# A change to a kernel

A Trainium2 kernel in raw Bass. Each change is traced through the code before it is run; then its result is given, and at the end why.

## The reference

~~~python
import numpy as np
import jax
import jax.numpy as jnp
def _softmax(x, axis=-1):
    return jax.nn.softmax(x, axis=axis)
def _gelu(x):
    return jax.nn.gelu(x, approximate=True)
def _silu(x):
    return jax.nn.silu(x)
def _sigmoid(x):
    return jax.nn.sigmoid(x)
def _layernorm(x, axis=-1, eps=1e-05):
    m = jnp.mean(x, axis=axis, keepdims=True)
    v = jnp.var(x, axis=axis, keepdims=True)
    return (x - m) / jnp.sqrt(v + eps)
def _scatter_add(tgt, idx, src, axis=0):
    return tgt.at[idx].add(src)
def _segment_sum(src, seg, n):
    return jax.ops.segment_sum(src, seg, n)
kernel_name = 'mk_xattn_ffn_d1_seqx_r4_a0ad05'
def setup_inputs(seed: int=0):
    np.random.seed(seed)
    _w = jnp.asarray
    def _rec_inputs():
        import jax
        import jax.numpy as jnp
        _rk = jax.random.key(seed)
        x = -0.0002928 + 1 * jax.random.normal(jax.random.fold_in(_rk, 1), (4, 1024, 256), jnp.float32)
        _lenS = 1024 - jax.random.randint(jax.random.fold_in(_rk, 7), (4,), 0, max(1, 1024 // 4) + 1, jnp.int32)
        _lenS2 = 77 - jax.random.randint(jax.random.fold_in(_rk, 8), (4,), 0, max(1, 77 // 4) + 1, jnp.int32)
        _ctx_1024P = jax.random.normal(jax.random.fold_in(_rk, 11), (4, 16, 256), jnp.float32)
        _ctx_1024c = jax.random.dirichlet(jax.random.fold_in(_rk, 511), 0.3 * jnp.ones((16,), jnp.float32), (4, 77))
        _ctx_1024t = jnp.einsum('bsk,bkd->bsd', _ctx_1024c, _ctx_1024P)
        _ctx_1024t = _ctx_1024t * jax.lax.rsqrt(jnp.mean(jnp.square(_ctx_1024t)) + 1e-12) * 0.953939
        ctx_1024 = 0.000227908 + 0.99994 * (_ctx_1024t + 0.3 * jax.random.normal(jax.random.fold_in(_rk, 611), (4, 77, 256), jnp.float32))
        return (x, ctx_1024)
    x, ctx_1024 = _rec_inputs()
    def _L0_xattn_setup():
        import jax, jax.numpy as jnp
        import numpy as np
        HEADS = 16
        key = jax.random.key(seed)
        ks = jax.random.split(key, 6)
        b, n, m, dim = (2, 512, 128, 256)
        s = dim ** (-0.5)
        return {'x': jax.random.normal(ks[0], (b, n, dim), jnp.float32), 'mem': jax.random.normal(ks[1], (b, m, dim), jnp.float32), 'Wq': jax.random.normal(ks[2], (dim, dim), jnp.float32) * s, 'Wkv': jax.random.normal(ks[3], (dim, 2 * dim), jnp.float32) * s, 'Wout': jax.random.normal(ks[4], (dim, dim), jnp.float32) * s, 'bout': jnp.zeros((dim,), jnp.float32)}
    _L0_xattn_all = _L0_xattn_setup()
    _L0_xattn_in = {k: v for k, v in _L0_xattn_all.items() if k in ('Wq', 'Wkv', 'Wout', 'bout')}
    del _L0_xattn_all
    def _L0_ffn_setup():
        import jax, jax.numpy as jnp
        import numpy as np
        B, S, N_EMBD = (4, 1024, 256)
        HIDDEN = 4 * N_EMBD
        M_BITS_FC = 3
        M_BITS_PROJ = 3
        BLOCK_K = 32
        def block_quant(v, m_bits, bk):
            *lead, K = v.shape
            vb = v.reshape(*lead, K // bk, bk)
            amax = jnp.max(jnp.abs(vb), axis=-1, keepdims=True)
            tiny = jnp.asarray(2.0 ** (-126), v.dtype)
            e = jnp.floor(jnp.log2(jnp.maximum(amax, tiny)))
            scale = jnp.exp2(e - m_bits)
            q = jnp.round(vb / scale) * scale
            q = vb + jax.lax.stop_gradient(q - vb)
            return q.reshape(v.shape)
        def lowprec_linear(x, w, b, m_bits, bk):
            xq = block_quant(x, m_bits, bk)
            wq = block_quant(w, m_bits, bk)
            return jnp.einsum('bsk,nk->bsn', xq, wq) + b
        key = jax.random.key(seed)
        k0, k1, k2 = jax.random.split(key, 3)
        x = jax.random.normal(k0, (B, S, N_EMBD), jnp.float32)
        w_fc = jax.random.normal(k1, (HIDDEN, N_EMBD), jnp.float32) * (1.0 / np.sqrt(N_EMBD))
        b_fc = jnp.zeros((HIDDEN,), jnp.float32)
        w_proj = jax.random.normal(k2, (N_EMBD, HIDDEN), jnp.float32) * (1.0 / np.sqrt(HIDDEN))
        b_proj = jnp.zeros((N_EMBD,), jnp.float32)
        return {'x': x, 'w_fc': w_fc, 'b_fc': b_fc, 'w_proj': w_proj, 'b_proj': b_proj}
    _L0_ffn_all = _L0_ffn_setup()
    _L0_ffn_in = {k: v for k, v in _L0_ffn_all.items() if k in ('w_fc', 'b_fc', 'w_proj', 'b_proj')}
    del _L0_ffn_all
    return {'x': x, 'ctx_1024': ctx_1024, 'L0_xattn_Wq': _L0_xattn_in['Wq'], 'L0_xattn_Wkv': _L0_xattn_in['Wkv'], 'L0_xattn_Wout': _L0_xattn_in['Wout'], 'L0_xattn_bout': _L0_xattn_in['bout'], 'L0_ffn_w_fc': _L0_ffn_in['w_fc'], 'L0_ffn_b_fc': _L0_ffn_in['b_fc'], 'L0_ffn_w_proj': _L0_ffn_in['w_proj'], 'L0_ffn_b_proj': _L0_ffn_in['b_proj']}
def reference(x, ctx_1024, L0_xattn_Wq, L0_xattn_Wkv, L0_xattn_Wout, L0_xattn_bout, L0_ffn_w_fc, L0_ffn_b_fc, L0_ffn_w_proj, L0_ffn_b_proj):
    import jax
    import jax.numpy as jnp
    def _L0_xattn_ref(x, mem, Wq, Wkv, Wout, bout):
        import jax, jax.numpy as jnp
        import numpy as np
        HEADS = 16
        b, n, dim = x.shape
        h = HEADS
        d = dim // h
        scale = d ** (-0.5)
        mem_len = mem.shape[1]
        q = x @ Wq
        xc = jnp.concatenate((mem, x), axis=1)
        kv = xc @ Wkv
        k, v = jnp.split(kv, 2, axis=-1)
        def to_heads(t):
            bb, nn, _ = t.shape
            return t.reshape(bb, nn, h, d).transpose(0, 2, 1, 3)
        q, k, v = (to_heads(q), to_heads(k), to_heads(v))
        dots = jnp.einsum('bhid,bhjd->bhij', q, k) * scale
        j = dots.shape[-1]
        i_idx = jnp.arange(n)[:, None]
        j_idx = jnp.arange(j)[None, :]
        mask = j_idx > i_idx + mem_len
        dots = jnp.where(mask[None, None], -jnp.inf, dots)
        attn = jax.nn.softmax(dots, axis=-1)
        out = jnp.einsum('bhij,bhjd->bhid', attn, v)
        out = out.transpose(0, 2, 1, 3).reshape(b, n, dim)
        return out @ Wout + bout
    def _L0_ffn_ref(x, w_fc, b_fc, w_proj, b_proj):
        import jax, jax.numpy as jnp
        import numpy as np
        B, S, N_EMBD = (4, 1024, 256)
        HIDDEN = 4 * N_EMBD
        M_BITS_FC = 3
        M_BITS_PROJ = 3
        BLOCK_K = 32
        def block_quant(v, m_bits, bk):
            *lead, K = v.shape
            vb = v.reshape(*lead, K // bk, bk)
            amax = jnp.max(jnp.abs(vb), axis=-1, keepdims=True)
            tiny = jnp.asarray(2.0 ** (-126), v.dtype)
            e = jnp.floor(jnp.log2(jnp.maximum(amax, tiny)))
            scale = jnp.exp2(e - m_bits)
            q = jnp.round(vb / scale) * scale
            q = vb + jax.lax.stop_gradient(q - vb)
            return q.reshape(v.shape)
        def lowprec_linear(x, w, b, m_bits, bk):
            xq = block_quant(x, m_bits, bk)
            wq = block_quant(w, m_bits, bk)
            return jnp.einsum('bsk,nk->bsn', xq, wq) + b
        h = lowprec_linear(x, w_fc, b_fc, M_BITS_FC, BLOCK_K)
        h = jax.nn.gelu(h, approximate=False)
        return lowprec_linear(h, w_proj, b_proj, M_BITS_PROJ, BLOCK_K)
    x = x + _L0_xattn_ref(_layernorm(x, axis=-1), ctx_1024, L0_xattn_Wq, L0_xattn_Wkv, L0_xattn_Wout, L0_xattn_bout)
    x = x + _L0_ffn_ref(_layernorm(x, axis=-1), L0_ffn_w_fc, L0_ffn_b_fc, L0_ffn_w_proj, L0_ffn_b_proj)
    return x
_drawn_inputs = setup_inputs
def setup_inputs(seed=0):
    import zlib
    import numpy as np
    out = dict(_drawn_inputs(seed))
    spreads = {'L0_xattn_bout': (0.0, 0.1), 'L0_ffn_b_fc': (0.0, 0.1), 'L0_ffn_b_proj': (0.0, 0.1)}
    factors = {}
    for name, (base, spread) in spreads.items():
        noise = np.random.default_rng([zlib.crc32(name.encode()), seed]).standard_normal(out[name].shape)
        drawn = base * np.exp(spread * noise) if base else spread * noise
        out[name] = jnp.asarray(drawn.astype(out[name].dtype))
    for name, factor in factors.items():
        out[name] = (out[name] * factor).astype(out[name].dtype)
    return out
~~~

## The kernel

This version passes the check below. Parts that the changes do not touch are left out, as marked.

~~~python
from contextlib import ExitStack
import concourse.bass as bass
from concourse import mybir
F32 = mybir.dt.float32
BF16 = mybir.dt.bfloat16
U32 = mybir.dt.uint32
I32 = mybir.dt.int32
ACT = mybir.ActivationFunctionType
ALU = mybir.AluOpType
AXX = mybir.AxisListType.X
P = 128
B, N, D = 4, 1024, 256
CTX = 77
HEADS, DH = 16, 16
HID = 4 * D
BLK = 32
MBITS = 3
EPS = 1e-5
TT = N // P
KT = -(-(CTX + N) // P)
KEYS = KT * P
KD = D // P
KH = HID // P
GH = 4
GROUPS = HEADS // GH
CHUNK = 512
CHUNKS = N // CHUNK
SUB = CHUNK // P
SLOTS = 6
Q_PART = (0, 1, 0, 1, 2, 0)
K_PART = (0, 0, 1, 1, 0, 2)
GUARD = SLOTS * DH
ROWS = GUARD + 3
HIDDEN_SCORE = -2.0 ** 126
RSQRT_SEED = float(0x5F3759DF)
ROUND = 1.5 * 2.0 ** (23 - MBITS)
SAFE = 40.0
SAFE_SQ = (SAFE / DH ** -0.5) ** 2
VW = DH + 1
# ... lines 40 to 57 left out
STEPS = chunk_steps()
NS = len(STEPS)
SLOT_N = GROUPS * NS
def diagonal(seg):
    t, first, n, _ = seg
    return max(min(P * t - CTX + P, first + n) - first, 0)
CUT_STEPS = [sum(any(diagonal(s) for s in segs) for _, segs in STEPS[:i]) for i in range(NS + 1)]
CHUNK_LAST = [max(i for i, (c, _) in enumerate(STEPS) if c == cc) for cc in range(CHUNKS)]
UNITS = 10
PIECE = (0, 2, 1, 3, 4)
K_COLS = [(0, 512), (512, 1024), (1024, KEYS)]
def plan():
    at = [[] for _ in range(SLOT_N)]
    at[0].append(("oTl", 0))
    for i in range(SUB):
        at[1 + i].append(("attT", SUB + i))
        at[2 + i].append(("wout", SUB + i))
    at[0].append(("x1b", 0))
    at[7].append(("ln2", 1))
    at[9].append(("x1b", 1))
    at[18].append(("q2", 1))
    for p, s in enumerate((3, 14, 25, 35)):
        for t in (2 * p, 2 * p + 1):
            at[s].append(("xqT", t))
            at[s + 1] += [("fc", 2 * t), ("fc", 2 * t + 1)]
        for d, item in ((2, ("hamax", 2 * p)), (3, ("hq", 2 * p)), (4, ("hamax", 2 * p + 1)), (5, ("hq", 2 * p + 1)),
                        (5, ("hT", 2 * p)), (6, ("proj", 2 * p)), (7, ("hT", 2 * p + 1)), (8, ("proj", 2 * p + 1))):
            at[s + d].append(item)
    at[14].append(("xres", 0))
    for i in range(SUB):
        at[42 + i // 2].append(("attT", i))
        at[43 + i // 2].append(("wout", i))
    at[45].append(("ln2", 0))
    at[47].append(("q2", 0))
    at[3].append(("ctxT", 0))
    at[1].append(("ln1", 0))
    at[5].append(("ln1", 1))
    for t in range(TT):
        at[4 + t if t < SUB else 5 + t].append(("xnT", t))
    for n, s in enumerate((13, 15, 17, 19, 21, 27, 29, 31, 33, 36)):
        at[s].append(("qk", n))
        at[s + 3].append(("norm", n))
    for t in range(KT):
        at[14 + 2 * t].append(("v", t))
    at[32] += [("vcopy", 0), ("vcopy", 1)]
    at[37].append(("vcopy", 2))
    at[SLOT_N - 1].append(("vcopy", 3))
    at[40].append(("over", 0))
    at[42].append(("flag", 0))
    for i in range(2):
        at[8 + 16 * i].append(("wquant", i))
        for n in range(4):
            at[12 + 16 * i + 2 * n].append(("wT", 4 * i + n))
    for g in range(GROUPS):
        for c in range(CHUNKS):
            s = NS * g + CHUNK_LAST[c] + 2
            if s < SLOT_N:
                at[s].append(("oT", CHUNKS * g + c))
    return at
def first_plan():
    items = [("ctxT", 0), ("ln1", 0), ("arrange", 0)] + [("xnT", t) for t in range(SUB)] + [("qk", 0), ("ln1", 1), ("qk", 1)]
    items += [("xnT", t) for t in range(SUB, TT)]
    for n in range(UNITS):
        if n >= 2:
            items.append(("qk", n))
        if n >= 1:
            items.append(("norm", n - 1))
        if n >= 2:
            items.append(("v", n - 2))
    items += [("v", KT - 1), ("norm", UNITS - 1)]
    return [items + [("over", 0), ("flag", 0)] + [("vcopy", g) for g in range(GROUPS)]]
def last_plan():
    def fc(t):
        return [("fc", 2 * t), ("fc", 2 * t + 1)]
    items = [("x1b", 0), ("xqT", 0), *fc(0), ("oTl", 0), ("xqT", 1), ("attT", 4), ("attT", 5), ("hamax", 0), ("wout", 4), *fc(1),
             ("hq", 0), ("wout", 5), ("attT", 6), ("attT", 7), ("xqT", 2), ("hamax", 1), ("hT", 0), ("wout", 6),
             ("wout", 7), *fc(2), ("hq", 1), ("proj", 0), ("ln2", 1), ("x1b", 1), ("xqT", 3), ("hT", 1), *fc(3), ("hamax", 2),
             ("proj", 1), ("hq", 2), ("q2", 1), ("hamax", 3), ("hT", 2), ("xqT", 4), *fc(4), ("proj", 2)]
    for t in range(3, TT):
        items.append(("hq", t))
        if t + 2 < TT:
            items.append(("xqT", t + 2))
        if t + 1 < TT:
            items.append(("hamax", t + 1))
        items.append(("hT", t))
        if t + 2 < TT:
            items += fc(t + 2)
        items.append(("proj", t))
    return [items]
PLAN = plan()
PLANS = {"pro": first_plan(), "epi": last_plan()}
STAGE = {k: "ffn" for k in ("oTl", "attT", "wout", "ln2", "q2", "x1b", "xqT", "fc", "hamax", "hq", "hT", "proj")}
STAGE.update({k: "prep" for k in ("ctxT", "ln1", "xnT", "qk", "norm", "v", "vcopy", "over", "flag")})
STAGE.update({k: "weights" for k in ("wquant", "wT")})
STAGE["oT"] = STAGE["xres"] = "att"
STAGE["arrange"] = "prep"
IN_BANK = ("attT", "wout", "xqT", "fc", "hT", "proj", "ctxT", "xnT", "qk", "norm", "v", "flag", "oT", "oTl", "wT")
NBANK = 3
BY_ACT = ("ctxT", "xnT", "v", "attT", "hT")
SECTIONS = {"pro": ("prep",), "first": ("att", "prep", "weights"), "loop": ("att", "ffn", "prep"),
            "last": ("att", "ffn"), "epi": ("ffn",)}
REPEAT = {"loop": B - 2}
def stage_of(item):
    kind, t = item
    if kind in ("attT", "wout") and t < SUB or kind in ("ln2", "q2") and t == 0:
        return "att"
    return STAGE[kind]
def slot_items(section, k):
    plan = PLANS.get(section, PLAN)
    return [it for it in plan[k] if stage_of(it) in SECTIONS[section]] if k < len(plan) else []
def bank_counts():
    where, base, step = {}, {}, {}
    total = [0] * NBANK
    for s in SECTIONS:
        items = [it for k in range(SLOT_N) for it in slot_items(s, k) if it[0] in IN_BANK]
        used = [0] * NBANK
        for n, it in enumerate(items):
            where[s, it] = (n % NBANK, used[n % NBANK])
            used[n % NBANK] += 1
        base[s], step[s] = list(total), used
        total = [a + REPEAT.get(s, 1) * u for a, u in zip(total, used)]
    return where, base, step
BANK_AT, BANK_BASE, BANK_STEP = bank_counts()
class Where:
    def __init__(self, section, att=None, it=0):
        self.section, self.it = section, it
        self.att = att
        self.ffn = B - 1 if section == "epi" else (None if att is None else att - 1)
        self.prep = 0 if section == "pro" else (None if att is None else att + 1)
    def batch(self, item):
        return self.att if stage_of(item) == "att" else self.ffn
    def bank(self, item):
        n, used = BANK_AT[self.section, item]
        return n, BANK_BASE[self.section][n] + used + self.it * BANK_STEP[self.section][n], \
            self.section == "pro" and used == 0
def build(nc, x, ctx_in, Wq, Wkv, Wout, bout, w_fc, b_fc, w_proj, b_proj, out):
    with ExitStack() as ctx:
        def sb(name, shape, dt=F32):
            return ctx.enter_context(nc.sbuf_tensor(name, shape, dt))
        def sem(name):
            return ctx.enter_context(nc.semaphore(name))
# ... lines 199 to 212 left out
        x_in = sb("x_in", [P, TT, D])
# ... lines 214 to 226 left out
        attT = sb("attT", [P, 2, KD, P])
        x_res = sb("x_res", [P, TT, D])
        x1 = sb("x1", [P, TT, D])
        xn2 = sb("xn2", [P, SUB, D])
        xq = sb("xq", [P, SUB, D], BF16)
        xqT = sb("xqT", [P, 2, KD, P], BF16)
        hid = sb("hid", [P, 2, HID])
        hq = sb("hq", [P, 2, HID], BF16)
        hT = sb("hT", [P, 2, KH, P], BF16)
# ... lines 236 to 244 left out
        over = sb("over", [2 * GH, KD], BF16)
# ... lines 246 to 254 left out
        amax = sb("amax", [P, 2048 // BLK])
        magic = sb("magic", [P, 2048 // BLK])
        psS = ctx.enter_context(nc.psum_tensor("psS", [P, 4, CHUNK], F32))
        psO = ctx.enter_context(nc.psum_tensor("psO", [P, CHUNK], F32))
        psD = [ctx.enter_context(nc.psum_tensor(f"psD{i}", [P, CHUNK], F32)) for i in range(NBANK)]
# ... lines 260 to 275 left out
        dve_ln = [sem("dve_ln1"), sem("dve_ln2")]
# ... lines 277 to 280 left out
        xn_ready = sem("xn_ready")
# ... lines 282 to 310 left out
        xq_ready = sem("xq_ready")
# ... lines 312 to 321 left out
        def taken(w, item):
            n, used, _ = w.bank(item)
            return bank_free[n], used + 1
        def read_flag(eng, b):
            eng.wait_ge(flag_ready, b + 1)
            eng.sem_inc(flag_seen, 1)
            return eng.value_load(flag_i[0:1, 0:1], min_val=0, max_val=2 * GH) > 0
        def sections(eng, emit):
            emit(Where("pro"))
            emit(Where("first", 0))
            with eng.Fori(1, B - 1) as b:
                emit(Where("loop", b, b - 1))
            emit(Where("last", B - 1))
            emit(Where("epi"))
        @block.sync
        def _(sp):
            def load(dst, src, s):
                sp.dma_start(dst, src).then_inc(s, 16)
# ... lines 340 to 347 left out
            def late_loads():
                load(w_rows.rearrange("p (t d) -> p t d", d=D), w_fc.rearrange("(t p) d -> p t d", p=P), fcw_loaded)
                load(bfc_rows, b_fc.rearrange("(a d) -> a d", a=1).to_broadcast([3, HID]), bfc_loaded)
                load(wo[:, :, :], Wout.rearrange("(k p) n -> p k n", p=P), biases_loaded)
                load(bout_all[:, :], bout.rearrange("(a d) -> a d", a=1).to_broadcast([P, D]), biases_loaded)
                load(bproj_all[:, :], b_proj.rearrange("(a d) -> a d", a=1).to_broadcast([P, D]), biases_loaded)
            def stack(b, g):
                buf, hf, lo = g % 2, g // 2, 64 * (g % 2)
                sp.wait_ge(parts_ready, b * UNITS + 5 * (hf + 1))
                if not (isinstance(b, int) and b == 0 and g < 2):
                    sp.wait_ge(pair_scored, (b * GROUPS + g - 1) * 2 * NS)
                for s in range(SLOTS):
                    sp.dma_start(q_stack[DH * s:DH * (s + 1), buf, :, :],
                                 q_parts[lo:lo + 64, hf, Q_PART[s], :]).then_inc(stacked[buf], 16)
                    sp.dma_start(k_stack[DH * s:DH * (s + 1), buf, :, :],
                                 k_parts[lo:lo + 64, hf, K_PART[s], :]).then_inc(stacked[buf], 16)
            def place_guard(b, g, guarded):
                with sp.If(guarded):
                    sp.wait_ge(guard_split, (b * GROUPS + g + 1) * 4)
                    for s in range(3):
                        sp.dma_start(q_stack[GUARD + s:GUARD + s + 1, g % 2, :, :],
                                     g_parts[:, s, :]).then_inc(guard_placed, 16)
                with sp.Else():
                    sp.sem_inc(guard_placed, 48)
# ... lines 372 to 488 left out
        def _(act):
            def arrange():
                for i, wt in enumerate((wq, wk)):
                    act.wait_ge(w_loaded, 16 * 2)
                    for kk in range(KD):
                        act.copy(wt[:, kk, :].rearrange("p (g d h) -> p g d h", g=GROUPS, d=DH),
                                 wqk_rows[i][:, kk, :].rearrange("p (g h d) -> p g d h", g=GROUPS, d=DH)
                                 ).then_inc(w_arranged, 1)
            def emit(w):
                a = w.att
                stages = SECTIONS[w.section]
                def exp(k, pair):
                    act.wait_ge(pair_scored, a * 2 * SLOT_N + 2 * k + pair + 1)
                    if k >= 2 or not isinstance(a, int) or a > 0:
                        act.wait_ge(pv_done, a * SLOT_N + k - 1)
                    n = sum(s[2] for s in STEPS[k % NS][1])
                    act.activation(probs[:, k % 2, 2 * pair:2 * pair + 2, 0:n], psS[:, 2 * pair:2 * pair + 2, 0:n],
                                   ACT.Exp, scale=DH ** -0.5).then_inc(probs_ready, 1)
                def copy_o(b, gc):
                    act.wait_ge(pv_done, b * SLOT_N + NS * (gc // CHUNKS) + CHUNK_LAST[gc % CHUNKS] + 1)
                    if gc >= 2 or not isinstance(b, int) or b > 0:
                        act.wait_ge(att_ready, b * GROUPS * CHUNKS + gc - 1)
                    act.copy(o_rows[:, gc % 2, :], psO[:, :]).then_inc(o_copied, 1)
                def read_out(item):
# ... lines 513 to 521 left out
                    if kind == "v":
                        if t == 0 and w.section != "pro":
                            act.wait_ge(v_copied, GROUPS * w.prep)
                        last = act.copy(v_new[:, t, :], ps[:, 0:D])
                    if kind == "attT":
                        if t % SUB >= 2:
                            act.wait_ge(*taken(w, ("wout", t - 2)))
                        last = act.copy(attT[:, t % 2, :, :], halves)
                    if kind == "hT":
                        if t >= 2:
                            act.wait_ge(*taken(w, ("proj", t - 2)))
                        last = act.copy(hT[:, t % 2, :, :].rearrange("p k n -> p (k n)"), ps[:, :].bitcast(BF16))
                    last.then_inc(bank_free[n], 1)
                def leading_parts(item):
                    t = item[1]
                    hf, u = t // 5, PIECE[t % 5]
                    n, used, _ = w.bank(item)
                    parts, lo, hi = (q_parts, CHUNK * u, CHUNK * (u + 1)) if u < 2 else (k_parts, *K_COLS[u - 2])
                    if w.section != "pro" and u == 0:
                        for s in stacked:
                            act.wait_ge(s, 16 * 2 * SLOTS * (2 * a + hf + 1))
                    act.wait_ge(bank_full[n], used + 1)
                    act.copy(parts[:, hf, 0, lo:hi], psD[n][:, 0:hi - lo]).then_inc(lead_ready, 1)
                    act.wait_ge(*taken(w, item))
                    act.copy(parts[:, hf, 1, lo:hi], rest[:, t % 2, 0:hi - lo]).then_inc(mid_ready, 1)
# ... lines 547 to 553 left out
                for k in range(SLOT_N):
# ... lines 555 to 557 left out
                    for item in slot_items(w.section, k):
# ... lines 559 to 564 left out
                        if item[0] == "fc":
# ... lines 566 to 568 left out
                            if t >= 2:
                                act.wait_ge(hq_ready, TT * w.ffn + t - 1)
                            act.activation(hid[:, t % 2, 512 * half:512 * (half + 1)], psD[n][:, :],
                                           ACT.Gelu).then_inc(bank_free[n], 1)
# ... lines 573 to 576 left out
            sections(act, emit)
        @block.vector
        def _(dve):
            def chain(s, ins, count):
                ins.then_inc(s, 1)
                dve.wait_ge(s, count)
            def layer_norm(src, dst, s, c0):
                for t in range(SUB):
                    last = dve.bn_stats(stats[:, t, :], src[:, t, :])
                chain(s, last, c0 + 1)
                even, odd = [stats[:, :, i:i + 3] for i in (0, 3)]
                dve.tensor_tensor(mean[:, :], even[:, :, 1], odd[:, :, 1], ALU.add)
                dve.tensor_tensor(rt[:, :], even[:, :, 1], odd[:, :, 1], ALU.subtract)
                chain(s, dve.tensor_tensor(var[:, :], even[:, :, 2], odd[:, :, 2], ALU.add), c0 + 2)
                dve.tensor_scalar(mean[:, :], mean[:, :], 0.5, None, ALU.mult)
                dve.tensor_scalar(var[:, :], var[:, :], 1.0 / D, EPS, ALU.mult, ALU.add)
                chain(s, dve.scalar_tensor_tensor(out=rs[:, :], in0=rt[:, :], scalar=0.25, in1=rt[:, :],
                                                  op0=ALU.mult, op1=ALU.mult), c0 + 3)
                chain(s, dve.tensor_tensor(var[:, :], var[:, :], rs[:, :], ALU.add), c0 + 4)
                chain(s, dve.tensor_scalar(rt[:, :].bitcast(U32), var[:, :].bitcast(U32), 1, None,
                                           ALU.logical_shift_right), c0 + 5)
                chain(s, dve.tensor_scalar(rs[:, :].bitcast(I32), rt[:, :].bitcast(I32), -1.0, RSQRT_SEED,
                                           ALU.mult, ALU.add), c0 + 6)
                for i in range(3):
                    chain(s, dve.tensor_tensor(rt[:, :], var[:, :], rs[:, :], ALU.mult), c0 + 7 + 3 * i)
                    chain(s, dve.scalar_tensor_tensor(out=rt[:, :], in0=rt[:, :], scalar=-0.5, in1=rs[:, :],
                                                      op0=ALU.mult, op1=ALU.mult), c0 + 8 + 3 * i)
                    chain(s, dve.scalar_tensor_tensor(out=rs[:, :], in0=rt[:, :], scalar=1.5, in1=rs[:, :],
                                                      op0=ALU.add, op1=ALU.mult), c0 + 9 + 3 * i)
                for t in range(SUB):
                    last = dve.tensor_scalar(dst[:, t, :], src[:, t, :], mean[:, t:t + 1], rs[:, t:t + 1],
                                             ALU.subtract, ALU.mult)
                return last
            def exponents(v, n, s, c0):
                nb = n // BLK
                chain(s, dve.tensor_reduce(amax[:, 0:nb], v.rearrange("p (a k) -> p a k", k=BLK), AXX, ALU.max,
                                           apply_absolute_value=True), c0 + 1)
                chain(s, dve.tensor_scalar(magic[:, 0:nb].bitcast(U32), amax[:, 0:nb].bitcast(U32), 0x7F800000, None,
                                           ALU.bitwise_and), c0 + 2)
                chain(s, dve.tensor_scalar(magic[:, 0:nb], magic[:, 0:nb], ROUND, None, ALU.mult), c0 + 3)
            def round_off(v, q, n, s, c0):
                nb = n // BLK
                vb = v.rearrange("p (a k) -> p a k", k=BLK)
                mb = magic[:, 0:nb].unsqueeze(2).to_broadcast([P, nb, BLK])
                chain(s, dve.tensor_tensor(vb, vb, mb, ALU.add), c0 + 4)
                return dve.tensor_tensor(q.rearrange("p (a k) -> p a k", k=BLK), vb, mb, ALU.subtract)
            def quantise(v, q, n, s, c0):
                exponents(v, n, s, c0)
                return round_off(v, q, n, s, c0)
            dve.memset(xcT[:, :, CTX + N:KEYS], 0.0)
            dve.memset(ones3[:, :], 1.0)
            dve.memset(ones8[:, :], 1.0)
# ... lines 629 to 631 left out
            with nc.allow_low_precision("zeros and ones"):
                dve.tensor_reduce(head_sum[:, :].rearrange("p (g h) -> p g h", g=2),
                                  ident[:, :].rearrange("p (g d h) -> p g h d", g=2, d=DH), AXX,
                                  ALU.add).then_inc(presets, 1)
            def emit(w):
                a = w.att
                stages = SECTIONS[w.section]
                def guard(g):
                    G = a * GROUPS + g
                    with dve.If(guarded):
# ... lines 642 to 653 left out
                        dve.tensor_tensor(g_parts[:, 2, :], g_rest[:, :], g_parts[:, 1, :],
                                          ALU.subtract).then_inc(guard_split, 1)
                    with dve.Else():
                        dve.sem_inc(guard_read, GH * TT)
                        dve.sem_inc(guard_split, 4)
                def handle(item):
                    kind, t = item
                    if kind in IN_BANK and kind not in BY_ACT and kind != "fc":
                        n, used, _ = w.bank(item)
                        ps = psD[n]
                        dve.wait_ge(bank_full[n], used + 1)
                        def evac(ins, ready=None):
                            ins.then_inc(bank_free[n], 1)
                            if ready is not None:
                                dve.wait_ge(bank_free[n], used + 1)
                                dve.sem_inc(ready, 1)
                    if kind == "ln1":
                        dve.wait_ge(x_loaded[t], 16 * (w.prep + 1))
                        layer_norm(x_in[:, SUB * t:SUB * (t + 1), :], x_in[:, SUB * t:SUB * (t + 1), :], dve_ln[0],
                                   15 * (2 * w.prep + t)).then_inc(xn_ready, 1)
                    if kind == "qk":
                        hf, u = t // 5, PIECE[t % 5]
                        parts, lo, hi = (q_parts, CHUNK * u, CHUNK * (u + 1)) if u < 2 else (k_parts, *K_COLS[u - 2])
                        if t >= 2:
                            dve.wait_ge(parts_ready, w.prep * UNITS + t - 1)
                        dve.wait_ge(lead_ready, w.prep * UNITS + t + 1)
                        evac(dve.tensor_tensor(rest[:, t % 2, 0:hi - lo], ps[:, 0:hi - lo], parts[:, hf, 0, lo:hi],
                                               ALU.subtract))
# ... lines 682 to 685 left out
                    if kind == "over":
                        c0 = 4 * w.prep
                        dve.wait_ge(*taken(w, ("norm", UNITS - 1)))
                        dve.tensor_reduce(norm_q[:, :], norms[:, :, 0:2], AXX, ALU.max)
                        chain(dve_b, dve.tensor_reduce(norm_k[:, :], norms[:, :, 2:5], AXX, ALU.max), c0 + 1)
                        chain(dve_b, dve.tensor_tensor(norm_q[:, :], norm_q[:, :], norm_k[:, :], ALU.mult), c0 + 2)
                        dve.tensor_scalar(over[:, :], norm_q[:, :], SAFE_SQ, None, ALU.is_gt).then_inc(over_ready, 1)
                    if kind == "flag":
                        c0 = 4 * w.prep + 2
# ... lines 695 to 698 left out
                    if kind == "wquant":
                        dve.wait_ge(fcw_loaded, 16 * (t + 1))
                        if t == 0:
# ... lines 702 to 705 left out
                            dve.tensor_tensor(bias_parts[2], bfc_rest, bias_parts[1],
                                              ALU.subtract).then_inc(bfc_parts, 3)
                        quantise(w_rows, w_quant, 2 * HID, dve_w, 3 + 4 * t).then_inc(w_taken, 1)
                    if kind == "wT":
                        i = t % 4
# ... lines 711 to 716 left out
                    if kind in ("oT", "oTl"):
                        b, t = (a, t) if kind == "oT" else (w.ffn, GROUPS * CHUNKS - 1)
                        g, c = t // CHUNKS, t % CHUNKS
                        rows = ps[:, :].rearrange("p (a b) -> p a b", b=32)
                        dve.reciprocal(o_rec[:, :], rows[:, :, DH]).then_inc(dve_o, 1)
                        dve.wait_ge(dve_o, b * GROUPS * CHUNKS + t + 1)
                        rec = o_rec[:, :].rearrange("p (s j) -> p s j", s=SUB)
# ... lines 724 to 727 left out
                    if kind == "wout":
                        dve.wait_ge(xres_biased, TT * w.batch(item) + t + 1)
                        evac(dve.tensor_tensor(x1[:, t, :], ps[:, 0:D], x_res[:, t, :], ALU.add), x1_ready if t == TT - 1 else None)
                    if kind == "ln2":
                        c0 = 20 * (2 * w.batch(item) + t)
                        dve.wait_ge(*taken(w, ("wout", SUB * (t + 1) - 1)))
                        chain(dve_ln[1], layer_norm(x1[:, SUB * t:SUB * (t + 1), :], xn2[:, :, :], dve_ln[1], c0),
                              c0 + 16)
                        dve.sem_inc(x1_read, 1)
                    if kind == "q2":
                        c0 = 20 * (2 * w.batch(item) + t)
                        if w.section == "first":
                            dve.wait_ge(bfc_placed, 48)
                        quantise(xn2[:, :, :].rearrange("p t d -> p (t d)"), xq[:, :, :].rearrange("p t d -> p (t d)"),
                                 SUB * D, dve_ln[1], c0 + 16).then_inc(xq_ready, 1)
                    if kind == "xqT":
                        evac(dve.tensor_copy(xqT[:, t % 2, :, :].rearrange("p k n -> p (k n)"),
                                             ps[:, 0:P].bitcast(BF16)))
                    if kind == "hamax":
                        dve.wait_ge(*taken(w, ("fc", 2 * t)))
                        dve.wait_ge(*taken(w, ("fc", 2 * t + 1)))
                        exponents(hid[:, t % 2, :], HID, dve_hq, 4 * (TT * w.ffn + t))
                    if kind == "hq":
                        round_off(hid[:, t % 2, :], hq[:, t % 2, :], HID, dve_hq,
                                  4 * (TT * w.ffn + t)).then_inc(hq_ready, 1)
                    if kind == "proj":
                        dve.wait_ge(x1_biased, 2 * w.ffn + t // SUB + 1)
                        dve.wait_ge(y_stored[t % 4], 16 * (TT // 4 * w.ffn + t // 4 + 1))
                        evac(dve.tensor_tensor(y[:, t % 4, :], ps[:, 0:D], x1[:, t, :], ALU.add))
                if "att" in stages:
# ... lines 758 to 766 left out
        def _(pe):
            pe.wait_ge(consts, 1)
            def emit(w):
                a = w.att
                stages = SECTIONS[w.section]
                def handle(item):
# ... lines 773 to 779 left out
                    if kind == "ctxT":
                        pe.wait_ge(ctx_loaded, 16 * (w.prep + 1))
                        for kk in range(KD):
                            last = pe.transpose(ps[:, kk * P:kk * P + CTX], ctx_rows[:, kk * P:(kk + 1) * P],
                                                ident[0:CTX, 0:CTX])
                    if kind == "xnT":
                        pe.wait_ge(xn_ready, 2 * w.prep + t // SUB + 1)
                        for kk in range(KD):
                            last = pe.transpose(ps[:, kk * P:(kk + 1) * P], x_in[:, t, kk * P:(kk + 1) * P], ident[:, :])
                    if kind == "qk":
                        hf, u = t // 5, PIECE[t % 5]
                        wt, lo, hi = (wq, CTX + CHUNK * u, CTX + CHUNK * (u + 1)) if u < 2 else (wk, *K_COLS[u - 2])
                        if w.section == "pro" and t == 0:
                            pe.wait_ge(w_arranged, 2 * KD)
                        pe.wait_ge(*taken(w, ("xnT", SUB - 1 if hi <= CTX + CHUNK else TT - 1)))
                        for kk in range(KD):
                            last = pe.matmul(ps[:, 0:hi - lo], wt[:, kk, hf * P:(hf + 1) * P], xcT[:, kk, lo:hi],
                                             start=(kk == 0), stop=(kk == KD - 1))
                    if kind == "v":
                        if w.section == "pro" and t == 0:
                            pe.wait_ge(wv_loaded, 16)
                        pe.wait_ge(*taken(w, ("xnT", TT - 1)))
                        for kk in range(KD):
                            last = pe.matmul(ps[:, 0:D], xcT[:, kk, P * t:P * (t + 1)], wv[:, kk, :],
                                             start=(kk == 0), stop=(kk == KD - 1))
                    if kind == "norm":
                        hf, u = t // 5, PIECE[t % 5]
                        lo, hi = (CHUNK * u, CHUNK * (u + 1)) if u < 2 else K_COLS[u - 2]
                        if w.section == "pro" and t == 0:
                            pe.wait_ge(presets, 2)
                        pe.wait_ge(squared, w.prep * UNITS + t + 1)
                        last = pe.matmul(ps[0:2 * GH, 0:hi - lo], head_sum[:, :], squares[:, t % 2, 0:hi - lo],
                                         start=True, stop=True)
                    if kind == "flag":
                        pe.wait_ge(over_ready, w.prep + 1)
                        last = pe.matmul(ps[:, 0:KD], ones8[:, :], over[:, :], start=True, stop=True)
                    if kind == "wT":
# ... lines 817 to 829 left out
                    if kind == "attT":
                        if t in (0, SUB):
                            pe.wait_ge(att_ready, GROUPS * CHUNKS * (w.batch(item) + 1) - 1 + t // SUB)
                        for kk in range(KD):
                            last = pe.transpose(ps[:, kk * P:(kk + 1) * P], att[:, t, kk * P:(kk + 1) * P], ident[:, :])
# ... lines 835 to 867 left out
                def guard(g):
                    G = a * GROUPS + g
# ... lines 870 to 922 left out
                def score_pair(k, pair):
                    g, (c, segs) = k // NS, STEPS[k % NS]
                    buf = g % 2
                    if k:
                        pe.wait_ge(probs_ready, a * 2 * SLOT_N + 2 * (k - 1) + pair + 1)
                    for j in (2 * pair, 2 * pair + 1):
                        for t, first, n, off in segs:
                            last = pe.matmul(psS[:, j, off:off + n], k_stack[0:ROWS, buf, j, P * t:P * (t + 1)],
                                             q_stack[0:ROWS, buf, j, first:first + n], start=True, stop=True)
                    last.then_inc(pair_scored, 1)
# ... lines 933 to 951 left out
_INS = ["x", "ctx_1024", "L0_xattn_Wq", "L0_xattn_Wkv", "L0_xattn_Wout", "L0_xattn_bout",
        "L0_ffn_w_fc", "L0_ffn_b_fc", "L0_ffn_w_proj", "L0_ffn_b_proj"]
_OUT = ((B, N, D), "float32")
def kernel(**inputs):
# ... lines 956 to 961 left out
    for name in _INS:
        a = _np.ascontiguousarray(inputs[name])
        arrays[f"in_{name}_dram"] = a
        args.append(nc.dram_tensor(f"in_{name}_dram", a.shape, _mybir.dt.from_np(a.dtype), kind="ExternalInput").ap())
    shape, dtype = _OUT
    args.append(nc.dram_tensor("out_0_dram", shape, _mybir.dt.from_np(_np.dtype(dtype)), kind="ExternalOutput").ap())
# ... lines 968 to 971 left out
~~~

## The check

Each version is built for the chip and then run in the instruction-level simulator with its race detector on. The run must end, and the outputs must be finite and agree with the reference within bounds. A version can fail by a data race, a semaphore race, a deadlock, NaN or inf, wrong values, a read of memory that it has not written, or a refusal by the build. The simulator fills memory that was never written with NaN and refuses most reads of bytes that still belong to an earlier tile.

## Change 1, to the kernel above

~~~diff
--- before.py
+++ after.py
@@ -74,8 +74,11 @@
         at[2 + i].append(("wout", SUB + i))
     at[0].append(("x1b", 0))
     at[7].append(("ln2", 1))
-    at[9].append(("x1b", 1))
+    at[8].append(("ln2root", 1))
+    at[9].append(("ln2end", 1))
+    at[10].append(("x1b", 1))
     at[18].append(("q2", 1))
+    at[19].append(("q2end", 1))
     for p, s in enumerate((3, 14, 25, 35)):
         for t in (2 * p, 2 * p + 1):
             at[s].append(("xqT", t))
@@ -87,11 +90,18 @@
     for i in range(SUB):
         at[42 + i // 2].append(("attT", i))
         at[43 + i // 2].append(("wout", i))
-    at[45].append(("ln2", 0))
-    at[47].append(("q2", 0))
+    at[44].append(("ln2", 0))
+    at[45].append(("ln2root", 0))
+    at[46].append(("ln2end", 0))
+    at[46].append(("q2", 0))
+    at[47].append(("q2end", 0))
     at[3].append(("ctxT", 0))
-    at[1].append(("ln1", 0))
-    at[5].append(("ln1", 1))
+    at[0].append(("ln1", 0))
+    at[1].append(("ln1root", 0))
+    at[2].append(("ln1end", 0))
+    at[4].append(("ln1", 1))
+    at[5].append(("ln1root", 1))
+    at[6].append(("ln1end", 1))
     for t in range(TT):
         at[4 + t if t < SUB else 5 + t].append(("xnT", t))
     for n, s in enumerate((13, 15, 17, 19, 21, 27, 29, 31, 33, 36)):
@@ -115,7 +125,8 @@
                 at[s].append(("oT", CHUNKS * g + c))
     return at
 def first_plan():
-    items = [("ctxT", 0), ("ln1", 0), ("arrange", 0)] + [("xnT", t) for t in range(SUB)] + [("qk", 0), ("ln1", 1), ("qk", 1)]
+    items = [("ctxT", 0), ("ln1", 0), ("ln1root", 0), ("ln1end", 0), ("arrange", 0)] + [("xnT", t) for t in range(SUB)] + \
+        [("ln1", 1), ("ln1root", 1), ("qk", 0), ("ln1end", 1), ("qk", 1)]
     items += [("xnT", t) for t in range(SUB, TT)]
     for n in range(UNITS):
         if n >= 2:
@@ -131,8 +142,8 @@
         return [("fc", 2 * t), ("fc", 2 * t + 1)]
     items = [("x1b", 0), ("xqT", 0), *fc(0), ("oTl", 0), ("xqT", 1), ("attT", 4), ("attT", 5), ("hamax", 0), ("wout", 4), *fc(1),
              ("hq", 0), ("wout", 5), ("attT", 6), ("attT", 7), ("xqT", 2), ("hamax", 1), ("hT", 0), ("wout", 6),
-             ("wout", 7), *fc(2), ("hq", 1), ("proj", 0), ("ln2", 1), ("x1b", 1), ("xqT", 3), ("hT", 1), *fc(3), ("hamax", 2),
-             ("proj", 1), ("hq", 2), ("q2", 1), ("hamax", 3), ("hT", 2), ("xqT", 4), *fc(4), ("proj", 2)]
+             ("wout", 7), *fc(2), ("hq", 1), ("proj", 0), ("ln2", 1), ("ln2root", 1), ("ln2end", 1), ("x1b", 1), ("xqT", 3), ("hT", 1), *fc(3), ("hamax", 2),
+             ("proj", 1), ("hq", 2), ("q2", 1), ("q2end", 1), ("hamax", 3), ("hT", 2), ("xqT", 4), *fc(4), ("proj", 2)]
     for t in range(3, TT):
         items.append(("hq", t))
         if t + 2 < TT:
@@ -146,8 +157,8 @@
     return [items]
 PLAN = plan()
 PLANS = {"pro": first_plan(), "epi": last_plan()}
-STAGE = {k: "ffn" for k in ("oTl", "attT", "wout", "ln2", "q2", "x1b", "xqT", "fc", "hamax", "hq", "hT", "proj")}
-STAGE.update({k: "prep" for k in ("ctxT", "ln1", "xnT", "qk", "norm", "v", "vcopy", "over", "flag")})
+STAGE = {k: "ffn" for k in ("oTl", "attT", "wout", "ln2", "ln2root", "ln2end", "q2", "q2end", "x1b", "xqT", "fc", "hamax", "hq", "hT", "proj")}
+STAGE.update({k: "prep" for k in ("ctxT", "ln1", "ln1root", "ln1end", "xnT", "qk", "norm", "v", "vcopy", "over", "flag")})
 STAGE.update({k: "weights" for k in ("wquant", "wT")})
 STAGE["oT"] = STAGE["xres"] = "att"
 STAGE["arrange"] = "prep"
@@ -159,7 +170,7 @@
 REPEAT = {"loop": B - 2}
 def stage_of(item):
     kind, t = item
-    if kind in ("attT", "wout") and t < SUB or kind in ("ln2", "q2") and t == 0:
+    if kind in ("attT", "wout") and t < SUB or kind in ("ln2", "ln2root", "ln2end", "q2", "q2end") and t == 0:
         return "att"
     return STAGE[kind]
 def slot_items(section, k):
@@ -580,7 +591,7 @@
             def chain(s, ins, count):
                 ins.then_inc(s, 1)
                 dve.wait_ge(s, count)
-            def layer_norm(src, dst, s, c0):
+            def ln_stats(src, s, c0):
                 for t in range(SUB):
                     last = dve.bn_stats(stats[:, t, :], src[:, t, :])
                 chain(s, last, c0 + 1)
@@ -593,6 +604,7 @@
                 chain(s, dve.scalar_tensor_tensor(out=rs[:, :], in0=rt[:, :], scalar=0.25, in1=rt[:, :],
                                                   op0=ALU.mult, op1=ALU.mult), c0 + 3)
                 chain(s, dve.tensor_tensor(var[:, :], var[:, :], rs[:, :], ALU.add), c0 + 4)
+            def ln_root(s, c0):
                 chain(s, dve.tensor_scalar(rt[:, :].bitcast(U32), var[:, :].bitcast(U32), 1, None,
                                            ALU.logical_shift_right), c0 + 5)
                 chain(s, dve.tensor_scalar(rs[:, :].bitcast(I32), rt[:, :].bitcast(I32), -1.0, RSQRT_SEED,
@@ -603,6 +615,7 @@
                                                       op0=ALU.mult, op1=ALU.mult), c0 + 8 + 3 * i)
                     chain(s, dve.scalar_tensor_tensor(out=rs[:, :], in0=rt[:, :], scalar=1.5, in1=rs[:, :],
                                                       op0=ALU.add, op1=ALU.mult), c0 + 9 + 3 * i)
+            def ln_apply(src, dst):
                 for t in range(SUB):
                     last = dve.tensor_scalar(dst[:, t, :], src[:, t, :], mean[:, t:t + 1], rs[:, t:t + 1],
                                              ALU.subtract, ALU.mult)
@@ -669,8 +682,12 @@
                                 dve.sem_inc(ready, 1)
                     if kind == "ln1":
                         dve.wait_ge(x_loaded[t], 16 * (w.prep + 1))
-                        layer_norm(x_in[:, SUB * t:SUB * (t + 1), :], x_in[:, SUB * t:SUB * (t + 1), :], dve_ln[0],
-                                   15 * (2 * w.prep + t)).then_inc(xn_ready, 1)
+                        ln_stats(x_in[:, SUB * t:SUB * (t + 1), :], dve_ln[0], 15 * (2 * w.prep + t))
+                    if kind == "ln1root":
+                        ln_root(dve_ln[0], 15 * (2 * w.prep + t))
+                    if kind == "ln1end":
+                        rows = x_in[:, SUB * t:SUB * (t + 1), :]
+                        ln_apply(rows, rows).then_inc(xn_ready, 1)
                     if kind == "qk":
                         hf, u = t // 5, PIECE[t % 5]
                         parts, lo, hi = (q_parts, CHUNK * u, CHUNK * (u + 1)) if u < 2 else (k_parts, *K_COLS[u - 2])
@@ -731,15 +748,21 @@
                     if kind == "ln2":
                         c0 = 20 * (2 * w.batch(item) + t)
                         dve.wait_ge(*taken(w, ("wout", SUB * (t + 1) - 1)))
-                        chain(dve_ln[1], layer_norm(x1[:, SUB * t:SUB * (t + 1), :], xn2[:, :, :], dve_ln[1], c0),
-                              c0 + 16)
+                        ln_stats(x1[:, SUB * t:SUB * (t + 1), :], dve_ln[1], c0)
+                    if kind == "ln2root":
+                        ln_root(dve_ln[1], 20 * (2 * w.batch(item) + t))
+                    if kind == "ln2end":
+                        c0 = 20 * (2 * w.batch(item) + t)
+                        chain(dve_ln[1], ln_apply(x1[:, SUB * t:SUB * (t + 1), :], xn2[:, :, :]), c0 + 16)
                         dve.sem_inc(x1_read, 1)
                     if kind == "q2":
                         c0 = 20 * (2 * w.batch(item) + t)
                         if w.section == "first":
                             dve.wait_ge(bfc_placed, 48)
-                        quantise(xn2[:, :, :].rearrange("p t d -> p (t d)"), xq[:, :, :].rearrange("p t d -> p (t d)"),
-                                 SUB * D, dve_ln[1], c0 + 16).then_inc(xq_ready, 1)
+                        exponents(xn2[:, :, :].rearrange("p t d -> p (t d)"), SUB * D, dve_ln[1], c0 + 16)
+                    if kind == "q2end":
+                        round_off(xn2[:, :, :].rearrange("p t d -> p (t d)"), xq[:, :, :].rearrange("p t d -> p (t d)"),
+                                  SUB * D, dve_ln[1], 20 * (2 * w.batch(item) + t) + 16).then_inc(xq_ready, 1)
                     if kind == "xqT":
                         evac(dve.tensor_copy(xqT[:, t % 2, :, :].rearrange("p k n -> p (k n)"),
                                              ps[:, 0:P].bitcast(BF16)))
~~~

### Trace

1. The hunks in order.
   - `plan()`, part 1: after `ln2` 1 in slot 7 come `ln2root` 1 (slot 8) and `ln2end` 1 (slot 9). `x1b` 1 moves to slot 10, and `q2end` 1 goes in slot 19 after `q2` 1 in slot 18.
   - `plan()`, part 2: `ln2` 0 in 44, `ln2root` 0 in 45, `ln2end` 0 and `q2` 0 in 46, `q2end` 0 in 47. `ln1` becomes three items in 0, 1, 2 and in 4, 5, 6.
   - `first_plan()`: `ln1` split, with `qk` 0 between `ln1root` 1 and `ln1end` 1.
   - `last_plan()`: `ln2` and `q2` split, pieces adjacent.
   - `STAGE` and `stage_of`: the new kinds get the stages of their parents.
   - `layer_norm` becomes `ln_stats`, `ln_root`, `ln_apply`, using `stats`, `mean`, `var`, `rt`, `rs`.
   - The handlers: `q2` keeps `exponents` (`amax`, `magic`); `q2end` does `round_off` (`magic`, `xn2`, `xq`, `xq_ready`).

2. Semaphore counts of the split layer norm. `ln_stats` chains c0+1 to c0+4, `ln_root` c0+5 and c0+6, then 7+3i, 8+3i, 9+3i up to c0+15. For `ln1` the stride is 15 per half: batch 0 covers 1..15 and 16..30, batch 1 31..60. For `ln2` `chain(dve_ln[1], ln_apply(...), c0 + 16)` follows, then `exponents` at base c0+16 makes 17, 18, 19, and `round_off` chains 20. The last subtract increments `xq_ready`, not `dve_ln[1]`. Stride 20 closes exactly. Order on `dve_ln[1]` is `ln2` 0 (44 to 47) of a batch and then `ln2` 1 (7 to 19) of the next section, so c0 goes 0, 20, 40 for batch 0 half 0, half 1, batch 1 half 0. The counts hold.

3. Are the layer-norm statistics overwritten between their pieces? They now live across slots, and `ln1` and `ln2` share them. In one section the spans are 0..2 (`ln1` 0), 4..6 (`ln1` 1), 7..9 (`ln2` 1), 44..46 (`ln2` 0). No two overlap. In the prologue `qk` 0 lies inside the span of `ln1` 1; its printed write is `rest[:, t % 2, ...]`, a different name. Other handlers seen in slots 0 to 9 write, among others, `o_rec`, `xqT`, `y`, `hid`, `hq`, `x1`, `amax`, `magic`, and none writes `mean` or `rs`. Reads of `rs` come after `chain(..., c0 + 15)`, a wait, which answers the Trainium skill's VectorE warning that the drain does not make a same-engine read-after-write safe. Closed for the printed lines.

4. Readiness of inputs. `ln2` 0 is now in slot 44, where `wout` 2 and 3 also sit (`at[43 + i // 2]`, i=2,3 gives 44). The `wout` append comes before `at[44].append(("ln2", 0))`, so the wait `taken(w, ("wout", 3))` follows their evacuation in list order. `ln1` 0 moved to slot 0 waits `x_loaded[0]` at 16*(prep+1). The load lines are left out, so the effect of the earlier wait cannot be settled on the page; the last printed reader of the old `x_in` is `xnT` 7 in slot 12 of the section before, which leaves ample room. `xnT` 0 is in slot 4 and `xnT` 4 in slot 9, after `ln1end` 0 in 2 and `ln1end` 1 in 6.

5. `x1b` 1 in slot 10. Its handler is left out. The printed consumer is `proj`, `dve.wait_ge(x1_biased, 2 * w.ffn + t // SUB + 1)`. In slots 9 and 11 it handles `proj` 0 and 1, needing 2*ffn+1, given by `x1b` 0 in slot 0. `proj` 4 is in slot 25+6=31. `ln2end` 1 (slot 9) increments `x1_read` before slot 10. No circular wait shows.

6. The `q2` split makes `magic` live from `q2` to `q2end`. Who else writes `magic`? `exponents` serves `hamax`, and `quantise` serves `wquant`. The `for p, s` loop with p=0, s=3: `hamax` 0 in 5, `hq` 0 in 6, `hamax` 1 in 7, `hq` 1 in 8. With p=1, s=14: `hamax` 2 in 16, `hq` 2 in 17, `hamax` 3 in 18, `hq` 3 in 19. With p=2: 27, 28, 29, 30. With p=3: 37, 38, 39, 40.
   `q2` 1 is in 18 and `q2end` 1 in 19. The question is whether `hamax` 3 falls between.

7. The order inside those slots. `at[18].append(("q2", 1))` and `at[19].append(("q2end", 1))` run before the p loop. So slot 18 holds `q2` 1 and then `hamax` 3; slot 19 holds `q2end` 1 and then `hq` 3. `slot_items` keeps that order. The emit loop on the vector engine is partly left out; taken in slot order the sequence is
   - `q2` 1: `exponents(xn2, 1024)` writes `magic[:, 0:32]`;
   - `hamax` 3: `exponents(hid[:, 1, :], HID)` writes the same `magic[:, 0:32]`, since HID = 1024 and 1024/32 = 32;
   - `q2end` 1: `round_off(xn2...)` reads `magic[:, 0:32]`, which now belongs to `hid`;
   - `hq` 3: reads the same values, correctly its own.
   Even with the opposite order inside slot 18, `hq` 3 in slot 19 would read the wrong magic. Before the change `quantise` finished in slot 18 before `hamax` 3.

8. Which sections run this? `q2` 1, `q2end` 1, `hamax` and `hq` are all stage "ffn". "first" lists att, prep, weights, so no. "loop" (att 1, 2) and "last" (att 3) contain ffn, so batches 0, 1 and 2, tokens 512 to 1023, are hit. In "epi" the items run `hq` 2, `q2`, `q2end`, `hamax` 3, adjacent, so batch 3 is right. The other pair, `q2` 0 in 46 and `q2end` 0 in 47, has no `hamax` (last at 39) and no `wquant` (8 and 24) between: right.

9. Is it a race or NaN? Both writes of `magic` are on one engine, each chained with a wait before the next (`chain(s, ..., c0 + 3)`). The values are finite, as amax exponents times `ROUND`. So neither.

10. Size of the error. `magic` sets the rounding grid, 2^(e-3) for a block maximum in [2^e, 2^(e+1)). The 32 blocks of `xn2` (4 tokens rows times 8 blocks) get exponents of a row of 1024 GELU outputs. A normalised block of 32 has |v| above 2 in roughly four of five blocks, step 0.25; a GELU block has its maximum above 2 in only about half. So around half the blocks get a different step, usually 0.125. The changed rounding has a standard deviation near 0.06 in those blocks, a few per cent of the hidden input, carried through both linear layers into half the tokens of three batches. That is well above float32-grade noise, though the bound is not printed.

11. Weighing. Counts, statistics and handoffs close on the printed lines, the unseen loads in step 4 aside. The certain fault is the overwritten `magic` between `q2` 1 and `q2end` 1, met on every loop trip and in "last", silent and finite. The forecast is wrong values; the remaining doubt is whether the tolerance absorbs the changed rounding grid.

Verdict before the run: it gives wrong values (chance of passing: 9 in 100).

### Result

The version gave wrong values.

~~~text
output 0 (4, 1024, 256): relative error 4.162e-02 (under 2e-2 is asked for); farthest at (0, 699, 3): 1.503365397453308 for 0.8187949657440186
~~~

## Trying a fix

Steps 7 and 8 already found the fault: `hamax` 3 replaces `magic` between `q2` 1 and `q2end` 1. The message fits: relative error 4.162e-02 against 2e-2, farthest at batch 0, token 699. Both pieces need slots after `hq` 3 and before `hamax` 4 and `xqT` 4.

~~~diff
--- before.py
+++ after.py
@@ -78,6 +78,6 @@
     at[9].append(("ln2end", 1))
     at[10].append(("x1b", 1))
-    at[18].append(("q2", 1))
-    at[19].append(("q2end", 1))
+    at[20].append(("q2", 1))
+    at[21].append(("q2end", 1))
     for p, s in enumerate((3, 14, 25, 35)):
         for t in (2 * p, 2 * p + 1):
~~~

In slots 20 and 21 no `hamax`, `hq` or `wquant` touches `magic`: `hq` 3 is in 19 and `hamax` 4 in 27. `xqT` 3 in 14 has read the old `xq`, and `xqT` 4 waits in 25. Counts on `dve_ln[1]`, `xq_ready` and the banks keep their order. The remaining risk is a second fault in left-out lines, such as the handler of `x1b` or the loads of `x_in`. Chance of passing: 92 in 100.

The patched version passed the check.

The run confirms that q2 and its end, kept clear of `hamax`, give right values; nothing was run on a chip. The patch cures the fault, at the cost of starting both pieces two slots later. "Both pieces need slots after `hq` 3" is too strong: columns 32 to 63 of `magic` and `amax` are another place, as are slots 14 and 15. That `xqT` 4 "waits in 25" rests on a left-out line.

## Why change 1 failed

The rule is in the code: `exponents` and `round_off` both use `magic` from column 0, so between the two calls nothing else may write the columns that the first call filled. `quantise` had protected these lines by making both calls within one item. A chip would likely be harmed too (not run), because the overwrite follows the order of the VectorE instructions, which the Trainium skill describes as one in-order queue.

The trace in hindsight. The forecast was right, and step 7 decided it. It read the vector emit loop, partly left out, as slot order; the reported token in tile 5 agrees, since the opposite order in slot 18 would spoil `hq` 3, whose tile holds tokens 384 to 511.

Step 10 says "standard deviation near 0.06 in those blocks". Nested grids of 0.25 and 0.125, with evenly spread values, differ by 0.125 half the time, so about 0.088. The result settles its open doubt over tolerance. Steps 4 and 5 rested on left-out `x_loaded` and `x1b` code; the patched version keeps those moves and passed.

To carry over. When a compute-and-use routine is split into separately scheduled items, list every other writer of the scratch it leaves live, here `magic`, and expand the schedule, append order within a slot included, between the two halves.
